# A change to a kernel

A Trainium2 kernel in raw Bass. Each change is traced through the code before it is run; then its result is given, and at the end why.

## The inputs

From the reference program:

~~~python
kernel_name = 'mk_macaron_d1_jaxref_r8_beb9ea'
_drawn_inputs = setup_inputs
def setup_inputs(seed: int=0):
    np.random.seed(seed)
    _w = jnp.asarray
    def _L0_attn_setup():
        import jax, jax.numpy as jnp
        import numpy as np
        D_MODEL = 128
        N_HEAD = 16
        HEAD_DIM = D_MODEL // N_HEAD
        EPS = 1e-06
        B, T = (4, 128)
        def _eml(x, agg, eps=EPS):
            return jnp.log(jnp.abs(x) + eps) - jnp.log(agg + eps)
        def _split_heads(t):
            b, s, _ = t.shape
            return t.reshape(b, s, N_HEAD, HEAD_DIM).transpose(0, 2, 1, 3)
        key = jax.random.key(seed)
        k0, k1, k2, k3 = jax.random.split(key, 4)
        x = jax.random.normal(k0, (B, T, D_MODEL), dtype=jnp.float32)
        bound = 0.1 / np.sqrt(D_MODEL)
        w_qkv = jax.random.uniform(k1, (3 * D_MODEL, D_MODEL), jnp.float32, -bound, bound)
        w_ky = jax.random.uniform(k2, (D_MODEL, D_MODEL), jnp.float32, -bound, bound)
        w_proj = jax.random.uniform(k3, (D_MODEL, D_MODEL), jnp.float32, -bound, bound)
        return {'x': x, 'w_qkv': w_qkv, 'w_ky': w_ky, 'w_proj': w_proj}
    _L0_attn_in = _L0_attn_setup()
    def _L0_ffn_setup():
        import jax, jax.numpy as jnp
        import numpy as np
        S, N, D, F, E = (256, 8, 128, 512, 8)
        STD = 0.02
        key = jax.random.key(seed)
        ks = jax.random.split(key, 5)
        x = jax.random.normal(ks[0], (S, N, D), dtype=jnp.float32)
        Wg = jax.random.normal(ks[1], (E, D), dtype=jnp.float32) * STD
        W1 = jax.random.normal(ks[2], (E, F, D), dtype=jnp.float32) * STD
        b1 = jnp.zeros((E, F), dtype=jnp.float32)
        W2 = jax.random.normal(ks[3], (E, D, F), dtype=jnp.float32) * STD
        b2 = jnp.zeros((E, D), dtype=jnp.float32)
        return {'x': x, 'Wg': Wg, 'W1': W1, 'b1': b1, 'W2': W2, 'b2': b2}
    _L0_ffn_in = _L0_ffn_setup()
    _d = {'L0_attn_x': _L0_attn_in['x'], 'L0_attn_w_qkv': _L0_attn_in['w_qkv'], 'L0_attn_w_ky': _L0_attn_in['w_ky'], 'L0_attn_w_proj': _L0_attn_in['w_proj'], 'L0_ffn_Wg': _L0_ffn_in['Wg'], 'L0_ffn_W1': _L0_ffn_in['W1'], 'L0_ffn_b1': _L0_ffn_in['b1'], 'L0_ffn_W2': _L0_ffn_in['W2'], 'L0_ffn_b2': _L0_ffn_in['b2']}
    _x0 = _d['L0_attn_x']
    _d['L0_attn_x'] = jax.random.normal(jax.random.fold_in(jax.random.key(seed), 1), (4, 512, 128), dtype=_x0.dtype)
    del _x0
    return _d
def setup_inputs(seed=0):
    import zlib
    import numpy as np
    out = dict(_drawn_inputs(seed))
    spreads = {'L0_ffn_b1': (0.0, 0.8), 'L0_ffn_b2': (0.0, 0.457)}
    factors = {'L0_attn_w_qkv': 8.0,
     'L0_attn_w_ky': 8.0,
     'L0_attn_w_proj': 8.0,
     'L0_ffn_Wg': 2.965,
     'L0_ffn_W1': 5.925,
     'L0_ffn_W2': 5.367}
    for name, (base, spread) in spreads.items():
        noise = np.random.default_rng([zlib.crc32(name.encode()), seed]).standard_normal(out[name].shape)
        drawn = base * np.exp(spread * noise) if base else spread * noise
        out[name] = jnp.asarray(drawn.astype(out[name].dtype))
    for name, factor in factors.items():
        out[name] = (out[name] * factor).astype(out[name].dtype)
    return out
~~~

## The kernel

This version passes the check below. Parts that the changes do not touch are left out, as marked.

~~~python
import numpy as np
import concourse.bass as bass
from concourse import mybir
from contextlib import ExitStack
P = 128
NT = 16
NB, TB = 4, 4
SEQ = TB * P
E, F = 8, 512
FC = F // P
W1_W = F + FC
RING = 4
FETCHED, FASTER = 4, 7
NS = NT + E - 1
H, HD = 16, 8
HP = H // 2
# ... lines 17 to 28 left out
STEPS = NB * HP
LAG = HP + 4
# ... lines 31 to 42 left out
TWO_SLOTS = LAG
# ... lines 44 to 50 left out
A_AT = HP - 1
R_AT = A_AT + 1
Q_AT = R_AT + 1
C_AT = LAG + HP - 1
V_AT = C_AT + 1
N_AT = LAG + HP + 1
T_AT = N_AT + 1
# ... lines 58 to 65 left out
LN_EARLY = (NB - 1) * HP + N_AT
TURN_AT = ((NB - 1) * HP + Q_AT + 8, (NB - 1) * HP + Q_AT + 9, STEPS + LAG - 1, (NB - 1) * HP + X_AT)
MIDDLE = (1, 2)
# ... lines 69 to 74 left out
def leaving(v):
    return v - 3 if v % 2 == 1 and 0 <= v - 3 < STEPS else None
def fills_before(s):
    return 3 * min(s, STEPS) + 3 * max(0, min(s - LAG, STEPS))
def a_fill(s, g):
    return fills_before(s) + (2 * g + 1 if s >= LAG else g)
def b_fill(v, g):
    return fills_before(v + LAG) + (2 * g if v + LAG < STEPS else g)
FILLS = [(kind, s - (LAG if kind else 0), g) for s in range(STEPS + LAG) for g in range(3)
         for kind in (1, 0) if 0 <= s - (LAG if kind else 0) < STEPS]
def direct(s, g):
    return s >= LAG and g in DIRECT
def by_act(v, g):
    return v + LAG < STEPS and g == 2
def dve_reads(n):
    return sum(not (by_act if kind else direct)(s, g) for kind, s, g in FILLS[:n + 1])
def exps_before(s):
    return 8 * min(s, LAG) + 2 * max(s - LAG, 0)
def directs_before(s):
    return len(DIRECT) * max(s - LAG, 0)
def slot(n):
    return n % 2 if n < 3 * TWO_SLOTS else (n + 2) % 3
def ao_fill(v):
    return b_fill(v, 2) if v < STEPS else fills_before(v + LAG)
def ao_shared(v):
    return v + 3 + LAG >= STEPS
def ao_bank(v):
    return 2 * slot(ao_fill(v + 3)) if ao_shared(v) else AV_BANK
HEADS_IN = {ao_fill(v + 3): v + 2 for v in range(0, STEPS, 2) if ao_shared(v)}
def build(nc, x_in, wattn_in, wg_in, w1_in, w2_in, b2_in, out):
# ... lines 105 to 108 left out
    with ctx:
# ... lines 110 to 124 left out
        NUM = R1[:, 6976:7488].rearrange("p (i h c) -> p i h c", i=TB, h=H)
# ... lines 126 to 157 left out
        rt = sb("rt", [P, 6, TB * H])
# ... lines 159 to 197 left out
        agg = sb("agg", [P, TB, 2, STEPS])
# ... lines 199 to 265 left out
        s_e = sem("exp_summed")
# ... lines 267 to 288 left out
        s_pool = sem("pool_chain")
        s_apre = sem("agg_sums_ready")
        s_arec = sem("agg_reciprocals_ready")
# ... lines 292 to 320 left out
        def _(sp):
# ... lines 322 to 400 left out
            sp.wait_ge(s_pb, 6 * STEPS)
# ... lines 402 to 405 left out
            sp.wait_ge(s_aotp, STEPS // 2)
# ... lines 407 to 416 left out
        def _(pool):
# ... lines 418 to 526 left out
            for m in range(2):
                pool.tensor_copy(WH[:, m, :].rearrange("p (half r q) -> p half r q", half=2, r=2 * HD),
                                 WA[:, WCOL[m], :].rearrange("p (r half q) -> p half r q", half=2, r=2 * HD))\
                    .then_inc(s_wh, 1)
            scatter_back(0)
            def term_of(m, term):
                return SP3[m // 2][:, term, m % 2 * SEQ:(m % 2 + 1) * SEQ]
            def second_term(m):
                pool.wait_ge(s_rem, m + 1)
                pool.tensor_copy(term_of(m, 1), REM[:, m % 2, :]).then_inc(s_mid, 1)
            def third_term(m):
                pool.wait_ge(s_mid, m + 1)
                pool.tensor_tensor(term_of(m, 2), REM[:, m % 2, :], term_of(m, 1), ALU.subtract).then_inc(s_lo, 1)
            def agg_sums(b):
                pool.wait_ge(s_e, exps_before((b + 1) * HP))
                if b:
                    pool.wait_ge(s_asum, directs_before((b + 1) * HP))
                a = agg[:, :, :, b * HP:(b + 1) * HP].rearrange("p i par s -> p (i par) s")
                by_pair = [rt[:, k, :].rearrange("p (i s) -> p i s", s=HP) for k in range(2)]
                link(pool.tensor_scalar(by_pair[0], a, 2.0, 5 * EPS, ALU.mult, ALU.add))
                pool.tensor_scalar(by_pair[1], a, 3 * EPS, None, ALU.add).then_inc(s_apre, 1)
            def scale_q(b):
                t4 = rt[:, 1, :]
                pool.wait_ge(s_arec, b + 1)
                link(pool.tensor_scalar(t4, t4, SCALE, None, ALU.mult))
                for i in range(TB):
                    q = QT[:, b * TB + i, :].rearrange("p (par d pair) -> p par d pair", par=2, d=HD)
                    r = spread(t4[:, i * H:(i + 1) * H].rearrange(
                        "p (par o pair) -> p par o pair", par=2, o=1), 2, HD)
                    pool.tensor_tensor(q, q, r, ALU.mult).then_inc(s_qsc, 1)
            def query_part(b, part):
                t0, t4, s_, u_, p_, den = (rt[:, j, :] for j in range(6))
                if part == 0:
                    link(pool.tensor_scalar(s_, t0, EPS, None, ALU.mult))
                    link(pool.tensor_tensor(u_, s_, s_, ALU.mult))
                    link(pool.tensor_scalar(p_, u_, 1.0 / 9.0, 1.0 / 7.0, ALU.mult, ALU.add))
                    return
                link(pool.tensor_tensor(p_, p_, u_, ALU.mult))
                link(pool.tensor_scalar(p_, p_, (1.0 / 5.0, 1.0 / 3.0, 1.0)[part - 1], None, ALU.add))
                if part == 3:
                    link(pool.tensor_tensor(p_, p_, s_, ALU.mult))
                    pool.tensor_scalar(ckf(b), p_, 2.0, None, ALU.mult).then_inc(s_ck, 1)
            def value_sums(b):
                if b == 0:
                    for i in (2, 3, 8):
                        pool.wait_ge(s_stk[i], STACK_DMAS)
                    pool.wait_ge(s_vc, NT)
                else:
                    pool.wait_ge(s_cv, b)
                of = [V[:, b * TB + i, :, 0:HD] for i in range(3)]
                pool.tensor_tensor(VS[:, 0], of[0], of[1], ALU.add).then_inc(s_vs1, 1)
                pool.wait_ge(s_vs1, b + 1)
                pool.tensor_tensor(VS[:, 1], VS[:, 0], of[2], ALU.add).then_inc(s_vs, 1)
            def key_counts(b):
                pool.wait_ge(s_ck, b + 1)
                if b:
                    pool.wait_ge(s_num, b)
                den = rt[:, 5, :]
                seen_h = spread(seen[:, :].rearrange("p (n o) -> p n o", o=1), 2, H)
                link(pool.tensor_tensor(den.rearrange("p (i h) -> p i h", i=TB), ck[:, b % 2, :, :],
                                        seen_h, ALU.mult))
                if b == NB - 1:
                    pool.tensor_scalar(den, den, EPS, None, ALU.add).then_inc(s_dpre, 1)
                else:
                    link(pool.tensor_scalar(den, den, EPS, None, ALU.add))
            def scaled_q_terms(b):
                pool.wait_ge(s_qrem, b + 1)
                if b:
                    pool.wait_ge(s_qps, STACK_DMAS * b)
                pool.tensor_copy(QP3[:, 1, :], QREM).then_inc(s_qmid, 1)
                pool.wait_ge(s_qmid, b + 1)
                pool.tensor_tensor(QP3[:, 2, :], QREM, QP3[:, 1, :], ALU.subtract).then_inc(s_qlo, 1)
            def normalise(b):
                aof = AO.rearrange("p i h c -> p (i h) c")
                numf = NUM.rearrange("p i h c -> p (i h) c")
                pool.wait_ge(s_vp, b + 1)
                pool.wait_ge(s_ao, HP * (b + 1))
                if b == NB - 1:
                    pool.tensor_tensor(numf, numf, aof[:, :, 0:HD], ALU.add).then_inc(s_sum, 1)
                    return
# ... lines 607 to 612 stand in the diff
            def clip_and_mask(s, g):
                n = directs_before(s) + g
                pool.wait_ge(s_exq, n)
                link(pool.tensor_scalar(CL[g][:, :, :], CL[g][:, :, :], EXP_MOST, EXP_LEAST, ALU.min, ALU.max))
                if g == 1:
                    diagonal = CL[1][:, :, 2 * P:4 * P].rearrange("p r (j k) -> p r j k", j=2)
                    pattern = [[0, 2], [0, 2], [-1, P]]
                else:
                    diagonal = CL[2][:, :, P:2 * P]
                    pattern = [[0, 2], [-1, P]]
                pool.affine_select(out=diagonal, in_=diagonal, compare_op=ALU.is_ge, fill=0.0, base=0,
                                   pattern=pattern, channel_multiplier=1).then_inc(s_clip, 1)
            def lower_triangle(v):
                pool.wait_ge(s_ln, 2 * v + 2)
                diagonal = weights(v)[:, :, J_OFF[2]:J_OFF[2] + P]
                pool.affine_select(out=diagonal, in_=diagonal, compare_op=ALU.is_ge, fill=0.0, base=0,
                                   pattern=[[0, 2], [1, P]], channel_multiplier=-1).then_inc(s_low, 1)
            def terms(s):
                m = s - 1 + FIRST_PROJECTIONS
                if s == 1:
                    second_term(2)
                    third_term(2)
                if 0 < s < A_AT:
                    second_term(m)
                    third_term(m)
                elif s == A_AT:
                    second_term(m)
                elif s == R_AT:
                    third_term(m - 1)
                    second_term(m)
                elif s == Q_AT:
                    third_term(m - 1)
                    second_term(m)
                    third_term(m)
            for s in range(END_STEP):
                if 0 < s - LAG <= STEPS - LAG:
# ... lines 649 to 655 stand in the diff
                    if at == Q_AT + (b in MIDDLE):
                        scaled_q_terms(b)
                    if at == (C_AT - 4 if b else C_AT - 5):
                        value_sums(b)
                    if at == V_AT:
                        key_counts(b)
                    if at == N_AT and s >= STEPS:
                        normalise(b)
                terms(s)
                for b in range(NB):
                    at = s - b * HP
                    if b in MIDDLE:
                        if at in (Q_AT + 2, Q_AT + 3, Q_AT + 4, Q_AT + 6):
                            query_part(b, min(at - Q_AT - 2, QUERY_PARTS - 1))
                    elif at == Q_AT:
                        for part in range(QUERY_PARTS):
                            query_part(b, part)
                if LAG <= s < STEPS:
                    for g in DIRECT:
                        clip_and_mask(s, g)
# ... lines 676 to 684 stand in the diff
            slot_experts(1)
            gather(1)
            scatter_back(1)
        @block.scalar
        def _(act):
            def tables(number):
                act.add_instruction(mybir.InstLoadActFuncSet(
                    name=nc.get_next_instruction_name(), act_func_set_id=number,
                    engine=mybir.EngineType.Activation, ins=[], outs=[]))
            def deviations(part):
                _, b0, b1 = LN_PARTS[part]
                act.wait_ge(s_var, part + 1)
                act.activation(lnt[:, 1, b0 * TB:b1 * TB], lnt[:, 0, b0 * TB:b1 * TB], ACT.Sqrt)\
                    .then_inc(s_std, 1)
            def copy_xnt(k, b0, b1, xnt):
                for g in range(b0, b1):
                    act.wait_ge(s_tp, NB * k + g + 1)
                    act.activation(xnt[:, g * SEQ:(g + 1) * SEQ], PS[:, TURN_BANK[k][g], :], ACT.Copy)\
                        .then_inc(s_xnt, 1)
            def normal_rows(n0, n1, norms):
                act.wait_ge(s_nb, norms)
                for n in range(n0, n1):
                    act.activation(XN1[:, n, :], X[:, n, :], ACT.Identity, bias=shift[:, n:n + 1],
                                   scale=lnt[:, 2, n:n + 1]).then_inc(s_xn, 1)
            def gelu(r, s, k):
                act.wait_ge(s_up, s + (r * NS + 1))
                for c in range(FC):
                    if c == 0 and (not isinstance(s, int) or s >= 2):
                        act.wait_ge(s_dn, s + (r * NS - 1))
                    last = act.activation(HT[:, k % 2, c * P:(c + 1) * P],
                                          PS[:, k % 2, c * P:(c + 1) * P], ACT.Gelu,
                                          bias=W1[:, k, F + c:F + c + 1])
                last.then_inc(s_h, 1)
            def ffn(r):
                act.wait_ge(s_shr, r + 1)
                act.activation(ex, ex, ACT.Exp).then_inc(s_ex, 1)
                act.wait_ge(s_th, r + 1)
                act.activation(TI[:, :, 0, :], TH, ACT.Identity, scale=number[:, 0:1]).then_inc(s_tin, 1)
                act.wait_ge(s_pos, r + 1)
                for k in range(RING):
                    e = act.value_load(emap[0:1, k:k + 1], min_val=0, max_val=E - 1)
                    act.dma_start(W1[:, k, :], w1_in[ds(e, 1), :, :].rearrange("o p n -> p (o n)"))\
                        .then_inc(s_w1[k], 16)
                tables(GELU)
                for k in range(RING):
                    gelu(r, k, k)
                with act.Fori(1, NS // RING) as g:
                    for k in range(RING):
                        gelu(r, g * RING + k, k)
                for s in range(NS // RING * RING, NS):
                    gelu(r, s, s % RING)
            tables(SQRT)
            copy_xnt(0, 0, 2, XNT1)
            deviations(0)
            act.dma_start(W2, w2_in).then_inc(s_w2, 16)
            copy_xnt(0, 2, 4, XNT1)
            normal_rows(0, 2, 1)
            deviations(1)
            normal_rows(2, 8, 1)
            normal_rows(8, 16, 2)
            tables(EXP_AND_LN)
            ffn(0)
            def first_term(m):
                u, c = m // 2, m % 2
                act.wait_ge(s_pj, m + 1)
                if u == 4:
                    for i in range(2):
                        act.wait_ge(s_stk0[i], STACK_DMAS)
                        act.wait_ge(s_stk[i], STACK_DMAS)
                if u == 5:
                    for i in (2, 3):
                        act.wait_ge(s_stk[i], STACK_DMAS)
                act.activation(SP3[u][:, 0, c * SEQ:(c + 1) * SEQ], PS[:, PJ_BANK + c, :], ACT.Copy)\
                    .then_inc(s_hi, 1)
            def second_term(m):
                u, c = m // 2, m % 2
                act.wait_ge(s_rem, m + 1)
                act.activation(SP3[u][:, 1, c * SEQ:(c + 1) * SEQ], REM[:, c, :], ACT.Copy)\
                    .then_inc(s_mid, 1)
            def q_rows(t):
# ... lines 765 to 785 left out
            def after(s):
# ... lines 787 to 796 left out
                if not LAG <= s < STEPS - 1:
# ... lines 798 to 804 left out
            def exponentials(s, g):
                act.wait_ge(s_read, dve_reads(a_fill(s, g)))
                for i, at in Y_TILES[g]:
                    for par in range(2):
                        e = CL[g][:, par, at:at + (i + 1) * P]
                        act.activation(e, e, ACT.Exp, scale=SCALE,
                                       accum_out=aggf[:, ds(s + (2 * i + par) * STEPS, 1)])\
# ... lines 812 to 818 left out
            def direct_exponentials(s, g):
                act.wait_ge(s_pa, 6 * s + 2 * (g + 1))
                if s == LAG:
                    act.wait_ge(s_e, exps_before(LAG))
# ... lines 823 to 845 left out
            for s in range(END_STEP):
                v = s - LAG
                if LAG <= s < STEPS:
                    for b in MIDDLE:
# ... lines 850 to 856 left out
                    if s > LAG:
# ... lines 858 to 862 left out
                else:
                    if s > STEPS and leaving(v) is not None:
                        av_out(leaving(v))
                    if 1 <= v <= STEPS:
                        logs(v - 1, 1)
                    if 0 <= v < STEPS:
                        logs(v, 0)
                if s < LAG:
# ... lines 871 to 889 left out
        def _(dve):
# ... lines 891 to 910 left out
            def inverse(part):
# ... lines 912 to 914 left out
                link(dve.reciprocal(inv, std))
# ... lines 916 to 968 left out
            def slot_map(r):
# ... lines 970 to 995 left out
                link(dve.reciprocal(ssum, ssum))
# ... lines 997 to 1062 left out
            dve.reciprocal(lnt[:, 2, 2 * TB:], lnt[:, 1, 2 * TB:]).then_inc(s_linv, 1)
# ... lines 1064 to 1069 left out
                if m >= 2:
                    dve.wait_ge(s_lo, m - 1)
                dve.tensor_tensor(REM[:, c, :], PS[:, PJ_BANK + c, :], SP3[u][:, 0, c * SEQ:(c + 1) * SEQ],
                                  ALU.subtract).then_inc(s_rem, 1)
            def v_rows(t):
                dve.wait_ge(s_qc, t + 1)
                for k in range(2):
                    dve.tensor_copy(V[:, 2 * t + k, :, 0:HD],
                                    PS[:, QV_BANK + t % 2, k * 2 * P + P:(k + 1) * 2 * P].rearrange(
                                        "p (h c) -> p h c", h=H)).then_inc(s_vc, 1)
            def last_term(m):
                u, c = m // 2, m % 2
                dve.wait_ge(s_mid, m + 1)
                dve.tensor_tensor(SP3[u][:, 2, c * SEQ:(c + 1) * SEQ], REM[:, c, :],
                                  SP3[u][:, 1, c * SEQ:(c + 1) * SEQ], ALU.subtract).then_inc(s_lo, 1)
            reloaded(0)
            layer_norm(2, XN2)
            for b in range(1, NB):
                reloaded(b)
            variance(3)
            remainder(0)
            inverse(3)
            remainder(1)
            for m in range(2):
                last_term(m)
            normal_rows(3, XN2)
            def clip_scores(s, g):
                n = Y_N[g]
                dve.wait_ge(s_pa, 6 * s + 2 * (g + 1))
                if s:
                    dve.wait_ge(s_e, exps_before(s - 1) + Y_EXPS[g])
                mask = MA[:, Y_MASK[g]:Y_MASK[g] + n].rearrange("p (o n) -> p o n", o=1)
                dve.scalar_tensor_tensor(
                    out=CL[g][:, :, :], in0=PS[:, SLOTS[slot(a_fill(s, g))], 0:n], scalar=-CLIP,
                    in1=spread(mask, 1, 2), op0=ALU.max, op1=ALU.min).then_inc(s_read, 1)
            def abs_scores(v, g):
                n, at = SEG_N[g], 512 * g
                dve.wait_ge(s_pb, 6 * v + 2 * (g + 1))
                if v == 2 and g == 0:
                    for i in (2, 3, 4, 5, 8):
                        dve.wait_ge(s_stk[i], STACK_DMAS)
                elif v >= 3:
                    dve.wait_ge(s_av, TB * ((v - 3) // 2) + (1, 3, 4)[g])
                mask = MB[:, SEG_MASK[g]:SEG_MASK[g] + n].rearrange("p (o n) -> p o n", o=1)
                dve.tensor_tensor(
                    weights(v)[:, :, at:at + n].bitcast(i32),
                    PS[:, SLOTS[slot(b_fill(v, g))], 0:n].bitcast(i32),
                    spread(mask, 1, 2), ALU.bitwise_and).then_inc(s_read, 1)
            def direct_sums(s, g):
                dve.wait_ge(s_clip, directs_before(s) + g)
                for i, at in Y_TILES[g]:
                    last = dve.reduce_sum(agg[:, i, :, s:s + 1].rearrange("p r o -> p (r o)"),
                                          CL[g][:, :, at:at + (i + 1) * P], axis=AX)
                last.then_inc(s_asum, 1)
            def heads_out(v):
                dve.wait_ge(s_aotp, v // 2 + 1)
                w = 2 * (HD + 1)
                bank = ao_bank(v)
                for par in range(2):
                    at = v % HP * (HD + 1) + par * HP * (HD + 1)
                    dve.tensor_copy(
                        AO.rearrange("p i h c -> p i (h c)")[:, :, at:at + w],
                        PS[:, bank, AO_COL:AO_COL + TB * 2 * w].rearrange("p (i r) -> p i r", i=TB)
                        [:, :, par * w:(par + 1) * w]).then_inc(s_ao, 1)
            def v_prefix(b):
                dve.wait_ge(s_cv, b + 1)
                dve.wait_ge(s_ck, b + 1)
                if b:
                    dve.wait_ge(s_ot, b)
                dve.tensor_tensor(NUM.rearrange("p i h c -> p (i h) c"),
                                  PS[:, 7, :].rearrange("p (h c) -> p h c", c=HD),
                                  over_e(ckf(b), HD), ALU.mult).then_inc(s_vp, 1)
            def scaled_q_terms(b):
                if b not in MIDDLE:
                    dve.wait_ge(s_qt, b + 1)
                    if b:
                        dve.wait_ge(s_qps, STACK_DMAS * b)
                    dve.tensor_copy(QP3[:, 0, :], PS[:, 7, :]).then_inc(s_qhi, 1)
                dve.wait_ge(s_qhi, b + 1)
                dve.tensor_tensor(QREM, PS[:, 7, :], QP3[:, 0, :], ALU.subtract).then_inc(s_qrem, 1)
# ... lines 1150 to 1158 stand in the diff
                if s == 1:
                    remainder(2)
                    dve.wait_ge(s_c, 9)
                    for t in range(FIRST_ROWS):
                        v_rows(t)
                if s and m < len(PROJECTIONS):
                    remainder(m)
                if FIRST_ROWS < s <= NT // 2:
                    v_rows(s - 1)
                for b in range(NB):
                    at = s - b * HP
                    if at == V_AT:
                        v_prefix(b)
                    if b == NB - 1 and at == N_AT:
                        dve.wait_ge(s_dpre, 1)
                        dve.wait_ge(s_ao, HP * NB)
                        den = rt[:, 5, :]
                        link(dve.tensor_tensor(den, den, AO.rearrange("p i h c -> p (i h) c")[:, :, HD],
                                               ALU.add))
                        dve.reciprocal(den, den).then_inc(s_drec, 1)
                        numf = NUM.rearrange("p i h c -> p (i h) c")
                        dve.wait_ge(s_sum, 1)
                        dve.wait_ge(s_drec, NB)
                        dve.tensor_tensor(numf, numf, over_e(den, HD), ALU.mult).then_inc(s_num, 1)
# ... lines 1183 to 1188 stand in the diff
                dve.tensor_tensor(xb, PS[:, 7, :].rearrange("p (n d) -> p n d", n=TB), xb,
                                  ALU.add).then_inc(s_xr, 1)
                dve.wait_ge(s_xr, b + 1)
            def den_reciprocal(b):
                dve.wait_ge(s_den, b + 1)
                dve.reciprocal(rt[:, 5, :], rt[:, 5, :]).then_inc(s_drec, 1)
            def full_step(s):
# ... lines 1196 to 1216 stand in the diff
            def between(s, g):
                for b in range(NB):
                    at = s - b * HP
                    if g == 0 and at == N_AT + 1 and b < NB - 1 and s >= STEPS:
                        den_reciprocal(b)
                    if b == 0 and at == X_AT + 1:
                        if g == 0:
                            residual(b)
                        if g == 1:
                            moments(b)
            for s in range(END_STEP):
                v = s - LAG
                if v == 1:
                    dve.wait_ge(s_lo, 12)
                if LAG <= s < STEPS:
                    full_step(s)
                    continue
                if s == STEPS:
                    direct_sums(s - 1, 1)
                    direct_sums(s - 1, 2)
                for g in range(3):
                    if 0 <= v < STEPS:
                        abs_scores(v, g)
                    if g == 2 and leaving(v) is not None:
                        heads_out(leaving(v))
                    if s < STEPS:
                        clip_scores(s, g)
                    between(s, g)
                after(s)
                if s == LN_EARLY - 1:
                    variance(4)
                if s == LN_EARLY:
                    inverse(4)
                    route_scores(1, 0)
            variance(5)
            route_ranks(1, 0)
            dve.wait_ge(s_std, 6)
            dve.reciprocal(lnt[:, 2, (NB - 1) * TB:], lnt[:, 1, (NB - 1) * TB:]).then_inc(s_linv, 1)
            route_scores(1, 1)
            route_ranks(1, 1)
            ffn(1)
        @block.tensor
        def _(pe):
            def turn(k, g):
                if k == 0:
                    pe.wait_ge(s_x[g], 16)
                if k == 2:
                    pe.wait_ge(s_xr, g + 1)
                if g >= 2 and k < 2:
                    pe.wait_ge(s_xnt, NB * k + g - 1)
                for j in range(TB):
                    n = g * TB + j
                    if k == 1:
                        pe.wait_ge(s_xn, NT + n + 1)
                    last = pe.transpose(PS[:, TURN_BANK[k][g], j * P:(j + 1) * P],
                                        (XN2 if k == 1 else X)[:, n, :], ident[:, :])
                last.then_inc(s_tp, 1)
            def gate(r, i, n0, n1):
                for n in range(n0, n1):
                    if n % TB == 0:
                        pe.wait_ge(s_xnt, 2 * NB * r + n // TB + 1)
                    last = pe.matmul(PS[:, SCORE_BANKS[r][i], n * E:(n + 1) * E], XNT1[:, n * P:(n + 1) * P],
                                     WC[:, :], start=True, stop=True)
                if n1 == ROUTE_TILES[r][i][1]:
                    last.then_inc(s_sc, 1)
            def ranks(r, i):
                n0, n1 = ROUTE_TILES[r][i]
                end = n1 + (n1 == NT)
                pe.wait_ge(s_oh, part_no(r, i))
                pe.matmul(PS[:, RANK_BANKS[r][i], n0 * E:end * E], utri[:, :], oh[:, n0:end, :],
                          start=True, stop=False)
                for n in range(end - 1):
                    first = max(n + 1, n0)
                    last = pe.matmul(PS[:, RANK_BANKS[r][i], first * E:end * E], onesb[:, :],
                                     spread(oh[:, n:n + 1, :], 1, end - first), start=False,
                                     stop=n == end - 2)
                last.then_inc(s_rk, 1)
            def idle_products(n, bank=6):
                for _ in range(n):
                    pe.matmul(PS[:, bank, :], onesb[:, :],
# ... lines 1297 to 1493 left out
            def after(s):
# ... lines 1495 to 1515 left out
                if not LAG <= s < STEPS - 1:
                    late(s)
            def late(s):
                for b in range(NB):
                    at = s - b * HP
                    if at == T_AT:
                        pe.wait_ge(s_num, b + 1)
                        for i in range(TB):
                            last = pe.transpose(PS[:, 7, i * P:(i + 1) * P],
                                                NUM[:, i, :, :].rearrange("p h c -> p (h c)"), ident[:, :])
# ... lines 1526 to 1532 left out
            for s in range(END_STEP):
                v = s - LAG
# ... lines 1535 to 1544 left out
                if 0 <= v < STEPS and v % HP == 0:
                    pe.wait_ge(s_qps, STACK_DMAS * (v // HP + 1))
                for g in range(3):
                    if g == 2 and s == LN_EARLY:
                        idle_products(3, RANK_BANKS[1][0])
                    if LAG <= s < STEPS:
# ... lines 1551 to 1554 left out
                        if g == 0 and s % 2 == 0 and s > LAG:
# ... lines 1556 to 1565 left out
                    else:
                        if g == 2 and leaving(v) is not None:
                            weighed_t(leaving(v))
                        if 0 <= v < STEPS:
# ... lines 1570 to 1577 left out
                        if s < STEPS:
# ... lines 1579 to 1581 left out
                    if s % HP == C_AT % HP and 0 <= s - C_AT < STEPS:
# ... lines 1583 to 1605 left out
            pe.wait_ge(s_ao, STEPS)
            pe.wait_ge(s_aot, STEPS // 2)
# ... lines 1608 to 1642 left out
~~~

## The check

Each version is built for the chip and then run in the instruction-level simulator with its race detector on. The run must end, and the outputs must be finite and agree with the reference within bounds. A version can fail by a data race, a semaphore race, a deadlock, NaN or inf, wrong values, a read of memory that it has not written, or a refusal by the build. The simulator fills memory that was never written with NaN and refuses most reads of bytes that still belong to an earlier tile.

## Change 1, to the kernel above

~~~diff
--- before.py
+++ after.py
@@ -607,6 +607,11 @@
                 den = rt[:, 5, :]
                 pool.tensor_tensor(den, den, aof[:, :, HD], ALU.add).then_inc(s_den, 1)
                 link(pool.tensor_tensor(numf, numf, aof[:, :, 0:HD], ALU.add))
+                if s >= STEPS:
+                    divide(b)
+            def divide(b):
+                den = rt[:, 5, :]
+                numf = NUM.rearrange("p i h c -> p (i h) c")
                 pool.wait_ge(s_drec, b + 1)
                 pool.tensor_tensor(numf, numf, spread(den.rearrange("p (n o) -> p n o", o=1), 2, HD),
                                    ALU.mult).then_inc(s_num, 1)
@@ -649,7 +654,7 @@
                     lower_triangle(s - LAG - 1)
                 for b in range(NB):
                     at = s - b * HP
-                    if at == (R_AT if b else A_AT):
+                    if at == A_AT and b == 0 or at == R_AT and not LAG <= s < STEPS:
                         agg_sums(b)
                     if at == R_AT and not LAG <= s < STEPS:
                         scale_q(b)
@@ -676,9 +681,12 @@
                     for b in range(NB):
                         at = s - b * HP
                         if at == R_AT:
+                            agg_sums(b)
                             scale_q(b)
                         if at == N_AT:
                             normalise(b)
+                        if at == N_AT + 1:
+                            divide(b)
             last_inverse(1, (NB - 1) * TB)
             pool.wait_ge(s_pa, TB * STEPS)
             scaled_differences(1)
@@ -1150,9 +1158,8 @@
             def after(s):
                 for b in range(NB):
                     at = s - b * HP
-                    if at == R_AT:
-                        dve.wait_ge(s_apre, b + 1)
-                        dve.reciprocal(rt[:, 0:2, :], rt[:, 0:2, :]).then_inc(s_arec, 1)
+                    if at == R_AT and b not in MIDDLE:
+                        agg_reciprocals(b)
                     if at == Q_AT and b not in MIDDLE:
                         scaled_q_terms(b)
                 m = s - 1 + FIRST_PROJECTIONS
@@ -1183,6 +1190,9 @@
                     if b and at == X_AT:
                         residual(b)
                         moments(b)
+            def agg_reciprocals(b):
+                dve.wait_ge(s_apre, b + 1)
+                dve.reciprocal(rt[:, 0:2, :], rt[:, 0:2, :]).then_inc(s_arec, 1)
             def residual(b):
                 dve.wait_ge(s_pr, b + 1)
                 xb = X[:, b * TB:(b + 1) * TB, :]
@@ -1196,21 +1206,21 @@
                 v = s - LAG
                 abs_scores(v, 0)
                 for b in MIDDLE:
+                    if s - b * HP == R_AT + 1:
+                        agg_reciprocals(b)
                     if s - b * HP == Q_AT + 1:
                         scaled_q_terms(b)
                 if v:
                     direct_sums(s - 1, 1)
+                clip_scores(s, 0)
+                between(s, 0)
+                abs_scores(v, 1)
+                if v:
+                    direct_sums(s - 1, 2)
+                between(s, 1)
                 for b in range(NB - 1):
                     if s - b * HP == N_AT + 1:
                         den_reciprocal(b)
-                if v and s % HP == 0:
-                    direct_sums(s - 1, 2)
-                clip_scores(s, 0)
-                between(s, 0)
-                abs_scores(v, 1)
-                if v and s % HP:
-                    direct_sums(s - 1, 2)
-                between(s, 1)
                 if leaving(v) is not None:
                     heads_out(leaving(v))
                 after(s)
~~~

### Trace

1. Hunks in order.
   - Pool `normalise`: the last multiply moves into a new `divide(b)`, called in place only for `s >= STEPS`. It touches `NUM`, `rt[:, 5]`, `s_drec`, `s_num`.
   - Pool step loop, head: the condition for `agg_sums(b)` is rewritten. It touches `agg`, `rt[:, 0:2]`, `s_e`, `s_asum`, `s_apre`.
   - Pool full-step tail: `agg_sums(b)` is added before `scale_q(b)`, and `divide(b)` at `N_AT + 1`.
   - DVE `after`: the reciprocal of `rt[:, 0:2]` now runs there only for `b not in MIDDLE`.
   - DVE: new function `agg_reciprocals(b)`, with the same wait on `s_apre` and the same increment of `s_arec`.
   - DVE `full_step`: `agg_reciprocals` is placed at `R_AT + 1`. `direct_sums(s - 1, 2)` always comes after `abs_scores(v, 1)`, and `den_reciprocal` comes after that.

2. Constants. `HP` = 8, `STEPS` = 32, `LAG` = 12, `A_AT` = 7, `R_AT` = 8, `Q_AT` = 9, `C_AT` = 19, `V_AT` = 20, `N_AT` = 21. Full steps are s = 12..31. `R_AT` falls at s = 8, 16, 24, 32 for b = 0..3, and `N_AT` at s = 21, 29, 37, 45.

3. `divide`: is every block divided exactly once? Blocks b = 0 and 1 normalise in full steps 21 and 29, where `s >= STEPS` is false, and `divide` follows at 22 and 30. Block b = 2 normalises at 37 and divides in place. Block b = 3 returns early, and DVE does its multiply. So `s_num` gets one increment per block. The closure reads `s` from the enclosing loop, which is bound when the call is made. `den` is next written by `key_counts(1)` at s = 28, after `pool.wait_ge(s_num, b)`. Three blocks go through `divide`, each once.

4. Does the later `divide` close a cycle? It waits on `s_drec >= b + 1`. DVE produces that in `den_reciprocal(0)` at step 22, after `direct_sums(21, 2)`, which needs only the step 21 clips that Pool has already queued. PE's `pe.wait_ge(s_num, b + 1)` sits in `late`, and the place of its call in full steps is left out. That side cannot be decided from the printed lines.

5. `agg_sums` condition: `at == A_AT and b == 0 or at == R_AT and not LAG <= s < STEPS`. `and` binds tighter than `or`, and the comparison chain binds tighter than `not`. The second clause does not exclude b = 0. By hand:
   - s = 7: b = 0 has at = 7, so the first clause is true and `agg_sums(0)` runs.
   - s = 8: b = 0 has at = 8 = `R_AT`, and `LAG <= 8` is false, so the second clause is true and `agg_sums(0)` runs again.
   - s = 16 and 24: b = 1 and 2 are in full steps, so the clause is false and the tail calls them instead.
   - s = 32: b = 3 runs once.

   The old condition, `at == (R_AT if b else A_AT)`, called b = 0 only at s = 7. The loop stands at step level beside `terms(s)`, so the steps before `LAG` do reach it.

6. What does the second call do? It waits on `s_e >= exps_before(8)` = 64, already met by the first call. With b = 0 it has no `s_asum` wait. It then rewrites `rt[:, 0]` through `by_pair[0]` and `rt[:, 1]` through `by_pair[1]`, and raises `s_apre` from 1 to 2. Only then does Pool reach `scale_q(0)` in the same step, whose `pool.wait_ge(s_arec, b + 1)` comes too late to protect those writes.

7. Does anything order the second write against DVE? In `after(8)` DVE runs `agg_reciprocals(0)`, since 0 is not in `MIDDLE`: `dve.wait_ge(s_apre, b + 1)` asks for 1. The first call at s = 7 satisfies that. The in-place `dve.reciprocal(rt[:, 0:2, :], rt[:, 0:2, :])` may therefore start while Pool rewrites the same 128 bytes-aligned rows of `rt`, or before or after it. (Correction: the region is two rows of `TB * H` = 64 elements each; the alignment is beside the point.)

8. Could another Pool wait between the two calls imply that the reciprocal is done? After the first call, step 7 runs `terms(7)`, which is `second_term(m)` with `pool.wait_ge(s_rem, m + 1)` for m = 6 + `FIRST_PROJECTIONS`. DVE raises that count with `remainder(m)` in `after(7)`, where m is the same number. That is a whole step before the reciprocal in `after(8)`. At s = 7 no `query_part` runs, `LAG <= s` is false, and the other head calls need at least at = 9. `link` is not printed, but it chains Pool's own instructions, since `s_pool` is named "pool_chain". The `s_e` wait asks for the same 64 that the first call already waited for, before the reciprocal could start. No printed edge runs from the reciprocal to the second write, nor from that write to the reciprocal, because DVE asks for only 1. The Trainium skill's architecture page says engines run in parallel, synchronise only through semaphores, and that unsynchronised concurrent access to the same memory is a real hazard. The accesses conflict on `rt[:, 0:2]`, and nothing separates them.

9. Consequences further on. `s_apre` is now one ahead. `agg_reciprocals(1)` at s = 17 waits for 2, which the duplicate already supplied, so it no longer waits for `agg_sums(1)` queued at Pool step 16. Likewise b = 2 waits for 3, which block 1 supplies. These are further unordered pairs on the same rows. If the second write lands after the reciprocal, `scale_q(0)` and `query_part(0, ...)` use sums in place of reciprocals, giving wrong values. No wait becomes unsatisfiable, since the count only runs high.

10. Remaining places.
   - Pool at s = 16 runs `agg_sums(1)` after the clips. Its `s_asum` wait covers sums through step 15, and DVE reaches `direct_sums(15, 2)` in step 16 without waiting for this call, so there is no cycle there.
   - `agg_reciprocals(1)` in step 17 comes after `abs_scores(v, 0)`. Pool's `scale_q(1)` at the end of step 16 waits for it. DVE's preceding `clip_scores(16, ...)` and `direct_sums(16, ...)` do not need later Pool clips. `direct_sums(16, 1)`, placed after it, waits on step 16 clips that Pool queued before `scale_q(1)`. No cycle follows.
   - `rt[:, 0:2]` is free of `query_part(0)`, which finishes in Pool order at s = 9.
   - The reordered DVE operations have the same operands as before, so no new operand legality arises.

11. Weighing. The duplicated `agg_sums(0)` at s = 8 exists on every schedule, and its writes to `rt[:, 0:2]` are unordered with DVE's reciprocal of those rows. It precedes the `s_apre` miscount at steps 17 and 25 and any wrong value that would come from it. The forecast is that the race detector reports a data race on `rt` between Pool and DVE.

Verdict before the run: it fails with a data race (chance of passing: 3 in 100).

### Result

The version failed with a data race.

~~~text
RaceCondition: Single-core race (core 0)
READ(rt) without proper synchronization with prior op WRITE(rt) which is Pool instruction #96, but this READ is only synchronized with Pool instructions through #94.
Prior Instruction I-786 :  PL TensorScalarPtr wait:S[exp_summed]>=64 out=[dt.float32@rt_set:[[384, 128], [1, 64]]] in=[dt.float32@agg_set:[[256, 128], [32, 8], [1, 8]], 2, 0.0000049999999999999996] op0=AluOpType.mult reverse0=False op1=AluOpType.add reverse1=False apply_transpose=False is_tensor_scalar_addr=False is_scalar_tensor_tensor=False is_tensor_tensor_scan=False negate_second_output=False  update:S[pool_chain]++1
Current Instruction I-3456 : DVE Reciprocal wait:S[agg_sums_ready]>=1 out=[dt.float32@rt_set:[[384, 128], [1, 128]]] in=[dt.float32@rt_set:[[384, 128], [1, 128]]]  update:S[agg_reciprocals_ready]++1
~~~

## Trying a fix

Step 5 found it, with steps 6 to 8: the write Pool #96, I-786, is the second `agg_sums(0)`, waiting for `exp_summed` 64; I-3456, waiting for `agg_sums_ready` 1, sees Pool only through #94. The `R_AT` clause must exclude block 0, which also mends step 9's miscount.

~~~diff
--- before.py
+++ after.py
@@ -655,5 +655,5 @@
                 for b in range(NB):
                     at = s - b * HP
-                    if at == A_AT and b == 0 or at == R_AT and not LAG <= s < STEPS:
+                    if at == A_AT and b == 0 or at == R_AT and b and not LAG <= s < STEPS:
                         agg_sums(b)
                     if at == R_AT and not LAG <= s < STEPS:
~~~

Block 0 is now summed only at s = 7, blocks 1 and 2 in the tails of 16 and 24, block 3 at 32. `s_apre` therefore rises once per block, and each reciprocal waits for its own sums. The patch adds no wait. The remaining risk is a fault hidden by the first: likely the left-out call of `late` in full steps, where PE waits on `s_num` and `divide` now follows the clips. A pass is likelier than that deadlock. Chance of passing: 85 in 100.

The patched version passed the check.

The patched version passes, so no second fault shows in the check; it was not run on a chip. The patch cures the fault: block 0 is summed once, and neither a wait nor an overlap is lost. The deadlock over `late`, named before the run as the remaining risk, did not occur. Its call in full steps is left out, so that was a guess. The moves of `divide` and `den_reciprocal` passed only together with the rest.

## Why change 1 failed

The deciding rule is in the Trainium skill's architecture overview: engines run in parallel and only semaphores order them. Before the change, `at == (R_AT if b else A_AT)` gave each block one call, so `s_apre` >= b + 1 covered its sums. The next block's call came after `scale_q(b)`, which waits for the reciprocal through `s_arec`. A chip could read half-rewritten rows (not run).

The trace in hindsight. The forecast was right, and step 5 decided it by running the condition at s = 7 and s = 8. Step 4's doubt about a cycle through PE's left-out `late` call, and step 10's reordering, are settled for the checker by the patched version, which keeps both. The miscount of step 9 comes from the same duplicate and is gone from the patched version; it would have reached block 3 at s = 32 as well, which step 9 does not list. Step 8 rested on `link` being Pool's own chain, which is unprinted; the message's `S[pool_chain]++1` supports it.

Two side remarks are false, and neither changes the forecast. Step 8 says that the other head calls need at least at = 9, but `scale_q` runs at `R_AT` = 8; it does not run at s = 7, and at s = 8 it follows the second `agg_sums(0)`. Step 10 lists `direct_sums(16, ...)` among the operations before `agg_reciprocals(1)`, but those sums run after it in step 17, as its own later sentence says of `direct_sums(16, 1)`.

To carry over. When a call's condition is split across two places in a step loop, evaluate it for every block and step: a second call also raises the counting semaphore, so the consumer's wait for `b + 1` alone no longer covers the last write.
